# A change to a kernel

A Trainium2 kernel in raw Bass. Each change is traced through the code before it is run; then its result is given, and at the end why.

## The inputs

From the reference program:

~~~python
kernel_name = 'mk_flamingo_gated_d4_seqx_r8_7754f0'
~~~

The reference program's inputs, by name, type and shape:

~~~text
x: float32 [8, 56, 256]
ctx_2048: float32 [8, 1500, 256]
itok_BxS_0_1023: int32 [8, 56]
mask_BxS2_bk0: bool [8, 1500]
mask_BxSxS2_ff0: float32 [8, 56, 1500]
g_xattn: float32 [4]
g_ffn: float32 [4]
L0_xattn_norm_w: float32 [256]
L0_xattn_wq: float32 [256, 256]
L0_xattn_wk: float32 [256, 256]
L0_xattn_wv: float32 [256, 256]
L0_xattn_wo: float32 [256, 256]
L0_xattn_wg: float32 [256, 256]
L0_ffn_gate_w: float32 [16, 256]
L0_ffn_w1: float32 [16, 352, 256]
L0_ffn_w2: float32 [16, 256, 176]
L0_ffn_shared_w1: float32 [704, 256]
L0_ffn_shared_w2: float32 [256, 352]
L1_xattn_W_kvc: float32 [256, 64]
L1_xattn_W_dq: float32 [256, 96]
L1_xattn_W_uq: float32 [96, 2048]
L1_xattn_W_qr: float32 [96, 1024]
L1_xattn_W_uk: float32 [64, 2048]
L1_xattn_W_kr: float32 [64, 64]
L1_xattn_W_uv: float32 [64, 2048]
L1_xattn_W_o: float32 [2048, 256]
L1_ffn_w_router: float32 [256, 16]
L1_ffn_we1: float32 [16, 256, 128]
L1_ffn_we3: float32 [16, 256, 128]
L1_ffn_we2: float32 [16, 128, 256]
L1_ffn_ws1: float32 [256, 512]
L1_ffn_ws3: float32 [256, 512]
L1_ffn_ws2: float32 [512, 256]
L2_xattn_wq: float32 [256, 256]
L2_xattn_bq: float32 [256]
L2_xattn_wk: float32 [256, 256]
L2_xattn_bk: float32 [256]
L2_xattn_wv: float32 [256, 256]
L2_xattn_bv: float32 [256]
L2_xattn_wo: float32 [256, 256]
L2_xattn_bo: float32 [256]
L2_ffn_router_gate: float32 [8, 256]
L2_ffn_expert_gate_up: float32 [8, 256, 256]
L2_ffn_expert_down: float32 [8, 128, 256]
L3_xattn_W_fc: float32 [256, 256]
L3_xattn_b_fc: float32 [256]
L3_xattn_W_q: float32 [256, 256]
L3_xattn_b_q: float32 [256]
L3_xattn_W_k: float32 [256, 256]
L3_xattn_b_k: float32 [256]
L3_xattn_W_v: float32 [256, 256, 1, 1]
L3_xattn_b_v: float32 [256]
L3_ffn_router_w: float32 [256, 8]
L3_ffn_gate_up_w: float32 [8, 256, 256]
L3_ffn_down_w: float32 [8, 128, 256]
L3_ffn_shared_gate_w: float32 [256, 128]
L3_ffn_shared_up_w: float32 [256, 128]
L3_ffn_shared_down_w: float32 [128, 256]
~~~

## The kernel

This version passes the check below. Parts that the changes do not touch are left out, as marked.

~~~python
import numpy as np
from contextlib import ExitStack
import concourse.bass as bass
from concourse import mybir
NSUB = 8
NB, NQ, QP = 8, 56, 64
TT, D, KT = 4, 256, 2
NTOK = NB * QP
NCTX, CH, NCH = 1500, 500, 3
CT, NCT = 125, 12
NH, NP, HD = 16, 8, 16
NEG = -1.0e30
MOE = [dict(I=96, U=36, E=16, K=6, per=2), dict(I=128, U=20, E=16, K=4, per=1),
       dict(I=128, U=8, E=8, K=2, per=1), dict(I=128, U=9, E=8, K=2, per=1)]
MOE_BASE = [0, 36, 56, 64]
LOOK, NW = 8, 9
GT, NG = 8, 7
GW = GT * NW
WB = NQ * NW
GR, NGT = 126, 4
R, QC, HDL = 64, 96, 128
SCALE1 = float(1.0 / np.sqrt(192.0).astype(np.float32))
def flamingo_kernel(nc, A, out):
# ... lines 24 to 27 left out
    with ctx:
        def sb(name, shape, dt=F32):
            return ctx.enter_context(nc.sbuf_tensor(name, shape, dt))
        sems = {}
        def sem(name):
            if name not in sems:
                sems[name] = ctx.enter_context(nc.semaphore(name))
            return sems[name]
# ... lines 36 to 39 left out
        tmp = sb("tmp", [128, TT, D])
        hT = sb("hT", [128, KT, NTOK])
        qT = sb("qT", [128, KT, NTOK])
        oT = sb("oT", [128, KT, NTOK])
        ident = sb("ident", [128, 128])
# ... lines 45 to 52 left out
        lg = sb("lg", [128, 10, TT, 16])
# ... lines 54 to 59 left out
        w3 = w0[:, 0:4]
        gw = sb("gw", [128, 4, KT, 16])
        wu = sb("wu", [128, 4, KT, 2 * 128])
        wd = sb("wd", [128, 4, D])
        ws = sb("ws", [128, 3, 2, KT, D], F32R)
        same_place = ctx.enter_context(ExitStack())
        SUP = same_place.enter_context(nc.sbuf_tensor("SUP", [128, 2, KT, NCTX], F32R))
        C = same_place.enter_context(nc.sbuf_tensor("C", [128, 2, KT, NCTX], F32R))
        K = same_place.enter_context(nc.sbuf_tensor("K", [128, 2, KT, NCTX], F32R))
        Qb = same_place.enter_context(nc.sbuf_tensor("Qb", [128, 2, KT, 8 * QP], F32R))
        same_place.close()
        maskf = same_place.enter_context(nc.sbuf_tensor("maskf", [128, 2, NCTX], F32))
# ... lines 72 to 79 stand in the diff
        qlo = oT
        sup_f = h[:, :, :].rearrange("p t d -> p (t d)")[:, 0:2 * CH].rearrange("p (r n) -> p r n", r=2)
        mx = sb("mx", [128, 4, 4])
        nm = sb("nm", [128, 4])
        rsum = sb("rsum", [128, 2, NP])
        rinv = sb("rinv", [128, 2, NP])
        oTs = sb("oTs", [128, 2, D])
        meanT = sb("meanT", [128, KT, NB])
        segf = sb("segf", [128, NB * NQ])
        seg = qT[:, 0, 0:NB * NQ].bitcast(I32)
# ... lines 90 to 98 left out
        wuqT = kflat[:, 0:1536].rearrange("p (h n) -> p h n", h=16)
        wukT = kflat[:, 1536:2560].rearrange("p (h n) -> p h n", h=16)
        wuvT = kflat[:, 2560:3584].rearrange("p (h n) -> p h n", h=16)
        wqr2 = kflat[0:QC, 3584:4608].rearrange("p (h n) -> p h n", h=16)
        wdq = kflat[:, 4608:4800].rearrange("p (k n) -> p k n", k=2)
        wkvc = kflat[:, 4800:4928].rearrange("p (k n) -> p k n", k=2)
        wkr = kflat[0:R, 4928:5056]
        wstk = kflat[:, 5056:5120]
        blk = kflat[:, 5120:5192]
        jrow = kflat[:, 5192:5201]
        kvm = kflat[:, 5201:5705]
        wo1 = win[:, 6000:10096].rearrange("p (h n) -> p h n", h=16)
        ocT = win[:, 6000:10096].rearrange("p (h n) -> p h n", h=8)
        wcomb = win[0:QC, 10096:12144].rearrange("p (h n) -> p h n", h=16)
# ... lines 113 to 119 left out
        qeff = area[:, 0:8192].rearrange("p (b h q) -> p b h q", b=NB, h=16)
        madd = [area[:, 8192:8192 + WB], sflat[:, 2520:2520 + WB]]
        kvn = [y[0:GW].rearrange("p k n -> p (k n)")[:, 0:896].rearrange("p (g c) -> p g c", g=NG)
               for y in (oT[:, :, :], h[:, :, :])]
        PT1 = qT[0:GW, :, :].rearrange("p k n -> p (k n)")[:, 0:896].rearrange("p (g c) -> p g c", g=NG)
        aflat = acc[:, :, :].rearrange("p t d -> p (t d)")
        kid, valid = aflat[:, 0:504], aflat[:, 504:1008]
        cosq = tmp[:, 0:2, :].rearrange("p t d -> p (t d)")
        sinq = tmp[:, 2:4, :].rearrange("p t d -> p (t d)")
# ... lines 129 to 138 stand in the diff
            return y.rearrange("p (b q) -> p b q", q=QP)[:, :, 0:NQ]
        ATT = {0: 0, 2: 1, 3: 2}
        NPROJ = {0: 12, 2: 12, 3: 18}
        PB = (0, 1, 2, 7)
# ... lines 143 to 145 left out
        def _(pool):
            def split_weights(m, src):
                n = 2 * split_count[0]
                nc.gpsimd.tensor_copy(ws[:, m, 0, :, :], src).then_inc(sem("ws_split"), 1)
                pool.wait_ge(sem("ws_split"), n + 1)
                nc.gpsimd.tensor_tensor(ws[:, m, 1, :, :], src, ws[:, m, 0, :, :].bitcast(F32), ALU.subtract
                                        ).then_inc(sem("ws_split"), 1)
                split_count[0] += 1
            split_count = [0]
            def context_rest(l, b):
                for j in range(4):
                    pool.wait_ge(sem("ctx_hi"), b * 4 + (32 * ATT[l] + j + 1))
                    pool.sem_inc(sem("waits_met"), 1)
                    o, c0 = j // 2, NCTX // 2 * (j % 2)
                    nc.gpsimd.tensor_tensor(C[:, 1, o, c0:c0 + NCTX // 2], ctxT[:, o, c0:c0 + NCTX // 2],
                                            C[:, 0, o, c0:c0 + NCTX // 2].bitcast(F32), ALU.subtract).then_inc(sem("ctx_lo"), 1)
            def support_rest(b):
                for g in range(FIRST):
                    pool.wait_ge(sem("k_lo"), b * 12 + (96 + g + 1))
                    pool.sem_inc(sem("waits_met"), 1)
# ... lines 166 to 184 stand in the diff
            def masks(b, bi):
                by9 = lambda y: y.rearrange("p (t j) -> p t j", j=NW)
                by72 = lambda y: y.rearrange("p (g n) -> p g n", g=NG)
                G_ = nc.gpsimd
                def step(k, ins):
                    ins.then_inc(sem("mask1_step"), 1)
                    pool.wait_ge(sem("mask1_step"), b * 7 + k)
                    pool.sem_inc(sem("waits_met"), 1)
                pool.wait_ge(sem("p1_taken"), b + 1)
                pool.sem_inc(sem("waits_met"), 1)
                step(1, G_.tensor_tensor(by9(kid), segf[:, bass.ds(b * NQ, NQ)].rearrange("p (t o) -> p t o", o=1).broadcast_to([128, NQ, NW]),
                                         jrow.rearrange("p (o j) -> p o j", o=1).broadcast_to([128, NQ, NW]), ALU.subtract))
# ... lines 197 to 203 left out
                G_.tensor_scalar(anyv[:, bi, 1, :], anyv[:, bi, 0, :], -1.0, 1.0, ALU.mult, ALU.add).then_inc(sem("mask1_made"), 1)
            with pool.Fori(0, NB // 2) as i:
                for bi in range(2):
# ... lines 207 to 210 left out
                    pool.sem_inc(sem("waits_met"), 1)
                    for t in range(NGT):
                        pool.indirect_dma_start(out=G[:, bi, t, :], out_offset=None, in_=A["ctxrows"],
# ... lines 214 to 217 left out
            if NSUB > 3:
                pool.wait_ge(sem("sub_done"), 3)
                pool.dma_start(w2, A["w2"]).then_inc(sem("w2_in"), 16)
                nc.gpsimd.memset(maskf[:, :, :], 0.0).then_inc(sem("mask_cleared"), 1)
# ... lines 222 to 241 stand in the diff
                a = ATT[l]
                sp.wait_ge(sem("ctx_lo"), b * 4 + (32 * a + 4))
                sp.sem_inc(sem("waits_met"), 1)
                if l == 0:
                    sp.wait_ge(sem("mean_done"), b * 2 + 2)
                    sp.sem_inc(sem("waits_met"), 1)
                sp.dma_start(ctxT, A["ctxT"][b]).then_inc(sem("ctx_in"), 16)
            sp.wait_ge(sem("x_cleared"), 1)
            for b in range(NB):
                sp.dma_start(x[QP * (b % 2):QP * (b % 2) + NQ, b // 2, :], A["x"][b]).then_inc(sem("x_in"), 16)
            load_context(0, 0)
            for dst, name in ((ident[:, :], "ident"), (turned_ident[:, :], "turned_ident"), (headmask[:, :], "headmask"), (cols[:, :], "cols"),
                              (w2n[:, :, :], "w2n"), (w0[:, :, :, :], "w0"), (gw[:, :, :, :], "gw")):
                sp.dma_start(dst, A[name]).then_inc(sem("const_in"), 16)
            sp.dma_start(tg[:, :], A["gates"].partition_broadcast(128)).then_inc(sem("const_in"), 16)
            sp.dma_start(seg, A["seg"].partition_broadcast(128)).then_inc(sem("const_in"), 16)
            sp.dma_start(gseg[0:GR, :], A["gseg"]).then_inc(sem("const_in"), 16)
            sp.dma_start(gidx[0:GR, 1:3, :], A["gconst"]).then_inc(sem("const_in"), 16)
            for r in range(3):
                sp.dma_start(rows[:, r, :], A["rows"][r].partition_broadcast(128)).then_inc(sem("const_in"), 16)
            def attention_loads(l):
                def load_mask(i, bi):
                    b = i * 2 + bi
                    if l == 0:
                        sp.wait_ge(sem("mask_used"), b + 1)
                        sp.sem_inc(sem("waits_met"), 1)
                        sp.dma_start(maskraw[:, bi, :], A["mask0"][b].partition_broadcast(128)).then_inc(sem(f"mask_in{bi}"), 16)
                    if l == 2:
                        sp.wait_ge(sem("mask_cleared"), 1)
                        sp.wait_ge(sem("mask_used"), b + (8 + 1))
                        sp.sem_inc(sem("waits_met"), 1)
                        for half in range(2):
                            sp.dma_start(maskf[QP * half:QP * half + NQ, bi, :], A["mask2"][b]).then_inc(sem(f"mask_in{bi}"), 16)
# ... lines 275 to 277 left out
                with sp.Fori(1, NB // 2) as i:
                    for bi in range(2):
                        load_context(l, i * 2 + bi)
                        load_mask(i, bi)
# ... lines 282 to 297 stand in the diff
                    for u in range(U - 1):
                        probabilities(u)
# ... lines 300 to 306 stand in the diff
                l = s // 2
# ... lines 308 to 313 stand in the diff
                    mixture_loads(l)
            sp.wait_ge(sem("sub_done"), NSUB)
            for b in range(NB):
                sp.dma_start(out[b], x[QP * (b % 2):QP * (b % 2) + NQ, b // 2, :]).then_inc(sem("stored"), 16)
            sp.wait_ge(sem("stored"), 16 * NB)
        @block.tensor
        def _(pe):
            n_tr = [0]
            def tokens_to_T(src):
                for k in range(KT):
                    for t in range(TT):
# ... lines 325 to 331 left out
                pe.wait_ge(sem("tr_dve"), n)
            def three_passes(out, w, x, k, first, last):
                for j, (wi, xi) in enumerate(((0, 0), (0, 1), (1, 0))):
                    ins = nc.tensor.matmul(out, w(wi, k), x(xi, k), start=first and j == 0, stop=last and j == 2)
                return ins
            def attention(l, part):
# ... lines 338 to 365 left out
                def project_rest(B, before):
                    src = C
                    if l == 3:
                        pe.wait_ge(sem("sup_lo"), B * 6 + 8)
                        features(B, FIRST, 0, SUP, before, PB)
                        src = SUP
# ... lines 372 to 451 left out
                with pe.Fori(0, NB // 2 - 1) as i:
                    batch(i * 2, True)
                    batch(i * 2 + 1, True)
                batch(NB - 2, True)
                batch(NB - 1, False)
            def mixture(l):
                I, U, base, E = MOE[l]["I"], MOE[l]["U"], MOE_BASE[l], MOE[l]["E"]
# ... lines 459 to 511 stand in the diff
                    last = nc.tensor.matmul(P[hh // 8][0:QC, 64 * (hh % 8):64 * (hh % 8) + 64], wuqT[:, hh, :],
                                            wukT[:, hh, :], start=True, stop=True)
                for hh in range(NH):
                    r, hp = 64 * (hh % 2), hh // 2
                    last = nc.tensor.matmul(P[2 + hp // 2][r:r + 64, D * (hp % 2):D * (hp % 2) + D], wuvT[:, hh, :],
                                            wo1[:, hh, :], start=True, stop=True)
            def window():
                wait_T()
                for k in range(KT):
                    last = nc.tensor.matmul(P[6][0:QC, :], wdq[:, k, :], hT[:, k, :], start=k == 0, stop=k == 1)
# ... lines 522 to 550 left out
                def key_terms(b, bi):
                    pe.wait_ge(sem("kv_sb"), b + 1)
                    nc.tensor.matmul(P[1][:, 0:WB], wkr, keff[bi][0:R, :], start=True, stop=True).then_inc(sem("kr_psum"), 1)
# ... lines 554 to 557 left out
                def rotate(b):
                    pe.wait_ge(sem("prod_sb"), b + 1)
                    nc.tensor.matmul(P[0][64:128, 0:WB], wstk, prod, start=True, stop=True).then_inc(sem("krs_psum"), 1)
# ... lines 561 to 615 left out
            for s in range(NSUB):
                l = s // 2
                if s % 2 == 0 and l in ATT:
                    if l:
                        pe.wait_ge(sem("acc_done"), MOE_BASE[l] + 2)
# ... lines 621 to 633 left out
                src = hT
                if l == 3:
# ... lines 636 to 643 left out
                    src = oT
# ... lines 645 to 677 left out
        def _(act):
            n_tr = [0]
            def transposed(dst, scale=1.0):
                n_tr[0] += 1
                act.wait_ge(sem("tr_psum"), n_tr[0])
                nc.scalar.activation(dst[:, 0, :], P[6][:, :], ACT.Copy, scale=scale).then_inc(sem("tr_act"), 1)
            def root(dst, src, n):
                act.wait_ge(sem("var_ready"), n)
                nc.scalar.activation(dst, src, ACT.Sqrt).then_inc(sem("std_ready"), 1)
# ... lines 687 to 694 left out
            def attention(l, part):
# ... lines 696 to 699 left out
                def leads(B, g, banks=PB):
                    for o in range(KT):
                        for c in range(NCH):
                            act.wait_ge(sem("proj_done"), B * NPROJ[l] + (pd + g + 1))
                            src = P[banks[g % len(banks)]][:, 0:CH]
# ... lines 705 to 707 left out
                            elif l == 0:
                                nc.scalar.activation(K[:, 0, o, CH * c:CH * c + CH], src, ACT.Copy).then_inc(sem("k_hi"), 1)
# ... lines 710 to 752 left out
                with act.Fori(0, NB // 2 - 1) as i:
# ... lines 754 to 757 left out
            def mixture(l):
                I, U, base = MOE[l]["I"], MOE[l]["U"], MOE_BASE[l]
                act.wait_ge(sem("lg_ready"), l + 1)
                if l < 3:
# ... lines 762 to 776 stand in the diff
                nc.scalar.activation(mkv[0:R, :], P[7][0:R, 0:NB], ACT.Copy, scale=1.0 / NCTX)
                for j in range(2):
                    last = nc.scalar.activation(wcomb[:, 8 * j:8 * j + 8, 0:R],
                                                P[j][0:QC, :].rearrange("p (h n) -> p h n", h=8), ACT.Copy)
                last.then_inc(sem("pre1_act"), 1)
                for hh in range(NH):
                    act.wait_ge(sem("qh_psum"), hh + 1)
                    nc.scalar.activation(qeff[0:64, :, hh, :], P[hh % 4][0:64, :].rearrange("p (b q) -> p b q", b=NB),
                                         ACT.Copy).then_inc(sem("qn_taken"), 1)
                act.wait_ge(sem("qr_taken"), NH)
                def take_rows(b, bi):
                    act.wait_ge(sem("g_turned"), b + (2 + 1))
                    nc.scalar.activation(gT[:, 0, :], P[0][:, 0:WB], ACT.Copy)
                    nc.scalar.activation(csT, P[2][:, 0:WB], ACT.Copy).then_inc(sem("g_act"), 1)
                def take_queries(b, bi):
                    nc.scalar.activation(qb1[bi], qeff[:, bass.ds(b, 1), :, :].rearrange("p b h q -> p q (b h)"),
                                         ACT.Copy).then_inc(sem("qb1_sb"), 1)
                def take_keys(b, bi):
                    act.wait_ge(sem("kvn_psum"), b + 1)
                    src = P[2][0:GW, 0:NG * R].rearrange("p (g n) -> p g n", g=NG)
# ... lines 797 to 799 left out
                    nc.scalar.activation(keff[bi][64:128, :], P[0][64:128, 0:WB], ACT.Copy).then_inc(sem("keff_sb"), 1)
                def batch(i, bi, more):
# ... lines 802 to 805 left out
                    nc.scalar.activation(P1, P1, ACT.Exp, scale=SCALE1).then_inc(sem("e1_sb"), 1)
# ... lines 807 to 826 left out
            for s in range(NSUB):
# ... lines 828 to 832 left out
                    attention(l, "first")
                root(sm[:, 1, :], sm[:, 0, :], nr)
                if s == 0:
                    nr += 1
# ... lines 837 to 842 stand in the diff
                    continue
                if l == 1:
                    window()
                    continue
# ... lines 847 to 860 left out
        def _(dve):
            steps, n_tr, n_root, signals = [0], [0], [0], [0]
            V = nc.vector
            def step(ins):
                steps[0] += 1
                ins.then_inc(sem("dve_step"), 1)
                dve.wait_ge(sem("dve_step"), steps[0])
            def signal(name, n=1):
                signals[0] += 1
                V.memset(flags[:, signals[0]:signals[0] + 1], 0.0).then_inc(sem(name), n)
            def wide(col, n):
                return col.rearrange("p (t o) -> p t o", o=1).broadcast_to([128, TT, n])
            def transposed(dst, scale=None):
                n_tr[0] += 1
                dve.wait_ge(sem("tr_psum"), n_tr[0])
                if scale is None:
                    V.tensor_copy(dst[:, 1, :], P[7][:, :]).then_inc(sem("tr_dve"), 1)
                else:
                    V.tensor_scalar(dst[:, 1, :], P[7][:, :], scale, None, ALU.mult).then_inc(sem("tr_dve"), 1)
            def inverse_root():
                n_root[0] += 1
                V.tensor_scalar(sm[:, 0, :], sm[:, 0, :], 1.0, None, ALU.mult).then_inc(sem("var_ready"), 1)
# ... lines 883 to 903 left out
            def residual(g, y):
                V.scalar_tensor_tensor(x[:, :, :].rearrange("p t d -> p (t d)"), y, tg[:, g:g + 1],
                                       x[:, :, :].rearrange("p t d -> p (t d)"), ALU.mult, ALU.add
                                       ).then_inc(sem("sub_done"), 1)
                dve.wait_ge(sem("sub_done"), (2 * g + 1) if g < 4 else 2 * (g - 4) + 2)
            def attention(l, part):
# ... lines 910 to 913 left out
                def queries(B):
                    for e, src in enumerate((qT, qlo)):
                        for k in range(KT):
                            V.tensor_tensor(Qb[:, e, k, :].rearrange("p (e q) -> p e q", e=8),
                                            src[:, k, bass.ds(B * QP, QP)].rearrange("p (o q) -> p o q", o=1).broadcast_to([128, 8, QP]),
                                            headmask[:, :].rearrange("p (e o) -> p e o", o=1).broadcast_to([128, 8, QP]),
                                            ALU.mult).then_inc(sem("qb_ready"), 1)
                def rests(B, g, banks=PB):
                    for o in range(KT):
                        for c in range(NCH):
                            dve.wait_ge(sem("k_hi"), B * pa + (na + g + 1))
                            src = P[banks[g % len(banks)]][:, 0:CH]
                            lead, rest = (K[:, e, o, CH * c:CH * c + CH] for e in range(2))
# ... lines 927 to 952 left out
                def maxima(n, B, bi, p):
                    r = p % 4
                    dve.wait_ge(sem("t_done"), n * 3 + 9)
                    for c in range(NCH):
                        dve.wait_ge(sem("s_done"), n * 3 + (c + 1))
                        dve.sem_inc(sem("waits_met"), 1)
# ... lines 959 to 968 left out
                def turned(n, p):
                    dve.wait_ge(sem("pv_done"), n + 1)
                    dve.wait_ge(sem("t_done"), n * 3 + (12 + 2))
                    V.tensor_copy(real(PT[0:CT, p % 2, 1, :]), real(P[TURN[1]][0:CT, :])).then_inc(sem("pt_dve"), 1)
                def normalise(B, i, bi):
# ... lines 974 to 979 left out
                    for e in range(2):
                        src = P[5][QP * e:QP * e + QP, 0:D].rearrange("q (p c) -> q p c", c=32)[:, :, HD * e:HD * e + HD]
                        dst = onat[QP * bi:QP * bi + QP, bass.ds(i, 1), :].rearrange("q o (p c) -> q (o p) c", c=32)[:, :, HD * e:HD * e + HD]
# ... lines 983 to 1021 left out
                with dve.Fori(0, NB // 2 - 1) as i:
# ... lines 1023 to 1027 left out
            def routing(l):
                E, K, U, per = (MOE[l][k] for k in ("E", "K", "U", "per"))
                def L(j):
                    return lg[:, j, :, 0:E]
# ... lines 1032 to 1038 stand in the diff
                    dve.wait_ge(sem("lg_exp"), l + 1)
                    step(V.tensor_reduce(s4(9), L(2), AX.X, ALU.add))
                    step(V.reciprocal(s4(10), s4(9)))
                    step(V.tensor_tensor(L(0), L(2), wide(s4(10), E), ALU.mult))
                else:
                    step(V.tensor_copy(L(0), src))
                    signal("lg_ready")
                for t in range(TT):
                    step(V.max(top8[:, t, :], lg[:, 0, t, 0:E]))
                step(V.tensor_tensor(L(3), L(0), top8[:, :, K - 1:K].broadcast_to([128, TT, E]), ALU.is_gt))
                step(V.tensor_tensor(L(4), L(0), top8[:, :, K - 1:K].broadcast_to([128, TT, E]), ALU.is_equal))
                step(V.tensor_reduce(s4(11), L(3), AX.X, ALU.add))
                step(V.tensor_scalar(s4(12), s4(11), -1.0, float(K), ALU.mult, ALU.add))
                step(V.memset(lg[:, 8, :, :], 1.0))
                for t in range(TT):
                    step(V.tensor_tensor_scan(lg[:, 5, t, 0:E], lg[:, 8, t, 0:E], lg[:, 4, t, 0:E], 0.0, ALU.mult, ALU.add))
                step(V.tensor_tensor(L(6), L(5), wide(s4(12), E), ALU.is_le))
                step(V.tensor_tensor(L(6), L(6), L(4), ALU.mult))
                step(V.tensor_tensor(L(6), L(6), L(3), ALU.add))
                if l == 3:
                    dve.wait_ge(sem("lg_exp"), 4)
# ... lines 1060 to 1066 stand in the diff
                    step(V.tensor_reduce(s4(13), L(9), AX.X, ALU.add))
                    step(V.reciprocal(s4(14), s4(13)))
                    step(V.tensor_tensor(L(9), L(9), wide(s4(14), E), ALU.mult))
                    if l == 1:
                        step(V.tensor_scalar(L(9), L(9), K / (K + 1.0), None, ALU.mult))
                step(V.memset(cw[:, :, :], 1.0 / (K + 1.0) if l == 1 else 1.0))
                for r in range(per):
                    dst = cw[:, :, 0:per * E].rearrange("p t (e r) -> p t e r", r=per)[:, :, :, r]
                    last = V.tensor_copy(dst, L(9))
                last.then_inc(sem("cw_ready"), 1)
# ... lines 1077 to 1098 stand in the diff
                    dve.wait_ge(sem("acc_done"), u + (base + 2))
                    for t in range(TT):
# ... lines 1101 to 1126 stand in the diff
                step(V.tensor_copy(segf[:, :], seg))
                step(V.tensor_copy(gidx[0:GR, 0, :], gseg[0:GR, :]))
                step(V.tensor_tensor(gidx[0:GR, 0, :], gidx[0:GR, 0, :], gidx[0:GR, 1, :], ALU.subtract))
                step(V.tensor_scalar(gidx[0:GR, 0, :], gidx[0:GR, 0, :], 0.0, NCTX - 1.0, ALU.max, ALU.min))
# ... lines 1131 to 1133 left out
            def window():
# ... lines 1135 to 1137 left out
                V.memset(ocT[:, :, :].rearrange("p h (b q) -> p h b q", q=QP)[:, :, :, NQ:QP], 0.0).then_inc(sem("pre1_dve"), 1)
                for hh in range(NH):
                    dve.wait_ge(sem("qh_psum"), hh + 1)
                    dst = qeff[64:128, :, hh, :]
# ... lines 1142 to 1144 left out
                    V.tensor_tensor(dst, dst, b8(rope2[64:128, :]), ALU.add).then_inc(sem("qr_taken"), 1)
# ... lines 1146 to 1150 left out
                def compressed_keys(b, bi):
                    dve.wait_ge(sem("kv_psum"), b + 1)
                    dve.wait_ge(sem("mask1_made"), b + 1)
                    V.tensor_tensor(by9(kvm)[0:R], by9(P[0][0:R, 0:WB]), anyv[0:R, bi, 0, :].rearrange("p (t o) -> p t o", o=1).broadcast_to([R, NQ, NW]),
                                    ALU.mult).then_inc(sem("kvm_made"), 1)
                    dve.wait_ge(sem("kvm_made"), b + 1)
                    V.scalar_tensor_tensor(by9(keff[bi])[0:R], anyv[0:R, bi, 1, :].rearrange("p (t o) -> p t o", o=1).broadcast_to([R, NQ, NW]),
                                           mkv[0:R, bass.ds(b, 1)], by9(kvm)[0:R], ALU.mult, ALU.add).then_inc(sem("kv_sb"), 1)
                def rotations(b):
                    dve.wait_ge(sem("kr_psum"), b + 1)
                    dve.wait_ge(sem("g_act"), b + 1)
                    V.tensor_tensor(prod, P[1][:, 0:WB], csT, ALU.mult).then_inc(sem("prod_sb"), 1)
                def batch(i, bi, more):
# ... lines 1164 to 1171 left out
                    V.tensor_tensor(by72(P1), by72(P1), bc(sm1[:, 0, :]), ALU.subtract).then_inc(sem("s1_sb"), 1)
# ... lines 1173 to 1177 left out
                    V.tensor_tensor(by72(P1), by72(P1), bc(sm1[:, 2, :]), ALU.mult).then_inc(sem("p1_sb"), 1)
# ... lines 1179 to 1182 left out
                    for e in range(2):
                        for j, m in ((0, 4), (1, 3)):
                            src = P[6 + j][64 * e:64 * e + 64, 0:128 * m].rearrange("p (t h x) -> p h t x", h=8, x=2)[:, :, :, e]
# ... lines 1186 to 1202 left out
            signal("t_done", 12)
            signal("pv_done", 2)
            signal("ctx_lo", 4)
            signal("mean_done", 2)
            signal("sup_lo", 2)
            signal("g_turned", 2)
            signal("mask_used", 2)
            signal("down_done", 4)
            signal("act_ready", 2)
            signal("acc_done", 2)
            signal("pt_act", 2)
# ... lines 1214 to 1220 stand in the diff
            dve.wait_ge(sem("w2T_psum"), 1)
            for m in range(2):
                step(V.tensor_copy(w2T[:, 2 * m:2 * m + 2, :].rearrange("p k d -> p (k d)"), P[6 + m][:, :]))
            dve.wait_ge(sem("x_in"), 16 * NB)
            for s in range(NSUB):
                l = s // 2
                layer_norm()
                if s == 0:
                    for t in range(TT):
                        step(V.tensor_tensor_reduce(tmp[:, t, :], h[:, t, :], h[:, t, :], 1.0, 0.0, ALU.mult, ALU.add,
# ... lines 1231 to 1290 left out
def _consts():
# ... lines 1292 to 1295 left out
    half = R // 2
# ... lines 1297 to 1314 left out
def kernel(**inputs):
# ... lines 1316 to 1340 left out
    gate = [a["L0_ffn_gate_w"].T, a["L1_ffn_w_router"], a["L2_ffn_router_gate"].T, a["L3_ffn_router_w"]]
# ... lines 1342 to 1355 left out
    def ups(gate_w, up_w):
# ... lines 1357 to 1378 left out
    A = {k[3:]: nc.dram_tensor(k, w.shape, mybir.dt.from_np(w.dtype), kind="ExternalInput").ap()
         for k, w in arrays.items()}
    A["prT"] = nc.dram_tensor("prT", (8, NTOK), mybir.dt.float32, kind="Internal").ap()
# ... lines 1382 to 1385 left out
~~~

## The check

Each version is built for the chip and then run in the instruction-level simulator with its race detector on. The run must end, and the outputs must be finite and agree with the reference within bounds. A version can fail by a data race, a semaphore race, a deadlock, NaN or inf, wrong values, a read of memory that it has not written, or a refusal by the build. The simulator fills memory that was never written with NaN and refuses most reads of bytes that still belong to an earlier tile.

## Change 1, to the kernel above

~~~diff
--- before.py
+++ after.py
@@ -72,8 +72,17 @@
         maskraw = same_place.enter_context(nc.sbuf_tensor("maskraw", [128, 2, NCTX // 4], I32))
         same_place.close()
         win = sb("win", [128, 3 * 2 * KT * NCTX + 2 * KT * 8 * QP])
+        same_place.enter_context(nc.sbuf_tensor("below_mixture", [128, KT * NCTX], F32))
+        mix = lambda name, shape, dt: same_place.enter_context(nc.sbuf_tensor(name, shape, dt))
+        hs = mix("hs", [128, 2, KT, NB * NQ], F32R)
+        act_b = mix("act_b", [128, 2, 2, NTOK], F32R)
+        wus = mix("wus", [128, 2, 2, KT, 2 * 128], F32R)
+        wds = mix("wds", [128, 2, 2, D], F32R)
+        sg = mix("sg", [128, 2, NB * NQ], F32)
+        pb = mix("pb", [128, 2, NB * NQ], F32)
+        same_place.close()
+        area = sb("area", [128, KT * NCTX + 2 * NCTX + 2 * NCH * 512])
         v = sb("v", [128, NCT, D])
-        area = sb("area", [128, KT * NCTX + 2 * NCTX + 2 * NCH * 512])
         ctxT = area[:, 0:KT * NCTX].rearrange("p (k n) -> p k n", k=KT)
         Sb = area[:, 2 * NCTX:4 * NCTX].rearrange("p (r n) -> p r n", r=2)
         PT = area[:, 4 * NCTX:].rearrange("p (r g n) -> p r g n", r=2, g=NCH)
@@ -129,10 +138,7 @@
         rope2 = h[:, 0:2, :].rearrange("p t d -> p (t d)")
         tflat = tmp[:, :, :].rearrange("p t d -> p (t d)")
         keff = [tflat[:, WB * j:WB * j + WB] for j in range(2)]
-        sg = Sb[:, 0, 0:1024].rearrange("p (k n) -> p k n", k=2)
-        act_b = Sb[:, 1, 0:1024].rearrange("p (k n) -> p k n", k=2)
-        pb = PT[:, 0, 0:2, :]
-        xin = area[:, 4 * NCTX + 1024:4 * NCTX + 3072].rearrange("p (a k n) -> p a k n", a=2, k=2)
+        upb = tmp[:, 0:2, :].rearrange("p t d -> p (t d)")[:, 0:NB * NQ]
         P = [ctx.enter_context(nc.psum_tensor(f"P{i}", [128, 512], F32)) for i in range(8)]
         block = ctx.enter_context(nc.Block())
         def real(y):
@@ -166,19 +172,36 @@
                     o, c = g // NCH, g % NCH
                     nc.gpsimd.tensor_tensor(SUP[:, 1, o, CH * c:CH * c + CH], sup_f[:, g % 2, :],
                                             SUP[:, 0, o, CH * c:CH * c + CH].bitcast(F32), ALU.subtract).then_inc(sem("sup_lo"), 1)
+            def split_units(l):
+                I, U, base = MOE[l]["I"], MOE[l]["U"], MOE_BASE[l]
+                def part(n, lead, rest, src, done):
+                    nc.gpsimd.tensor_copy(lead, src).then_inc(sem("unit_step"), 1)
+                    pool.wait_ge(sem("unit_step"), n)
+                    pool.sem_inc(sem("waits_met"), 1)
+                    nc.gpsimd.tensor_tensor(rest, src, lead.bitcast(F32), ALU.subtract).then_inc(sem(done), 1)
+                def unit(q, u, i):
+                    k = q % 2
+                    pool.wait_ge(sem(f"w_in{q}"), i * 32 + 32 * (base // 4 + 1))
+                    pool.wait_ge(sem("gu_done"), u * 2 + (2 * base + 2))
+                    pool.sem_inc(sem("waits_met"), 1)
+                    part(u * 2 + (2 * base + 1), wus[:, k, 0, :, 0:2 * I], wus[:, k, 1, :, 0:2 * I], wu[:, q, :, 0:2 * I], "up_split")
+                    pool.wait_ge(sem("down_done"), u + (base + 3))
+                    pool.sem_inc(sem("waits_met"), 1)
+                    part(u * 2 + (2 * base + 2), wds[0:I, k, 0, :], wds[0:I, k, 1, :], wd[0:I, q, :], "down_split")
+                pool.wait_ge(sem("sub_done"), 2 * l + 1)
+                with pool.Fori(0, U // 4) as i:
+                    for q in range(4):
+                        unit(q, i * 4 + q, i)
+                if U % 4:
+                    unit(0, U - 1, U // 4)
             pool.wait_ge(sem("const_in"), 16 * 14)
             split_weights(0, w0[:, 1])
             split_weights(1, w0[:, 2])
             context_rest(0, 0)
             with pool.Fori(1, NB) as b:
                 context_rest(0, b)
-            pool.wait_ge(sem("sub_done"), 1)
-            for dst, name in ((wuqT, "wuqT"), (wukT, "wukT"), (wuvT, "wuvT"), (wqr2, "wqr2"), (wdq, "wdq"),
-                              (wkvc, "wkvc"), (wkr, "wkr"), (wstk, "wstk"), (blk, "blk"), (wo1, "wo1"),
-                              (wcomb[:, :, 64:128], "wqr"), (cosq[64:128, :], "cosq"), (sinq[64:128, :], "sinq")):
-                pool.dma_start(dst, A[name]).then_inc(sem("w1_in"), 16)
-            pool.dma_start(w3, A["w3"]).then_inc(sem("w1_in"), 16)
-            pool.dma_start(jrow, A["jrow"].partition_broadcast(128)).then_inc(sem("w1_in"), 16)
+            if NSUB > 1:
+                split_units(0)
             pool.wait_ge(sem("rows_ready"), 1)
             pool.wait_ge(sem("w1_in"), 16 * 15)
             pool.wait_ge(sem("sub_done"), 2)
@@ -222,20 +245,27 @@
                 pool.wait_ge(sem("w2_in"), 16)
                 split_weights(0, w2[:, 0])
                 split_weights(1, w2[:, 1])
+                if NSUB > 4:
+                    context_rest(2, 0)
+                split_units(1)
             if NSUB > 4:
-                context_rest(2, 0)
                 with pool.Fori(1, NB) as b:
                     context_rest(2, b)
+            if NSUB > 5:
+                pool.wait_ge(sem("sub_done"), 5)
+                if NSUB > 6:
+                    split_weights(2, w3[:, 0])
+                    split_weights(0, w3[:, 2])
+                    split_weights(1, w3[:, 3])
+                    context_rest(3, 0)
+                split_units(2)
             if NSUB > 6:
-                pool.wait_ge(sem("sub_done"), 5)
-                split_weights(2, w3[:, 0])
-                split_weights(0, w3[:, 2])
-                split_weights(1, w3[:, 3])
-                context_rest(3, 0)
                 support_rest(0)
                 with pool.Fori(1, NB) as b:
                     context_rest(3, b)
                     support_rest(b)
+            if NSUB > 7:
+                split_units(3)
         @block.sync
         def _(sp):
             def load_context(l, b):
@@ -282,16 +312,25 @@
             def mixture_loads(l):
                 I, U, base = MOE[l]["I"], MOE[l]["U"], MOE_BASE[l]
                 def unit(q, u):
-                    sp.wait_ge(sem("down_done"), u + (base + 1))
+                    sp.wait_ge(sem("down_split"), u + (base + 1))
                     sp.sem_inc(sem("waits_met"), 1)
                     sp.dma_start(wu[:, q, :, 0:2 * I], A[f"up{l}"][u]).then_inc(sem(f"w_in{q}"), 16)
                     sp.dma_start(wd[0:I, q, :], A[f"down{l}"][u]).then_inc(sem(f"w_in{q}"), 16)
                 def probabilities(u):
-                    sp.wait_ge(sem("xin_ready"), u + 1)
-                    sp.dma_start(pb[:, u % 2, :], A["prT"][u].partition_broadcast(128)).then_inc(sem(f"pb_in{u % 2}"), 16)
+                    sp.wait_ge(sem("pb_used"), u + 1)
+                    sp.dma_start(pb[:, u % 2, :].rearrange("p (b q) -> p b q", q=NQ),
+                                 A["prT"][u].rearrange("(b q) -> b q", q=QP)[:, 0:NQ].partition_broadcast(128)
+                                 ).then_inc(sem(f"pb_in{u % 2}"), 16)
+                for q in range(4):
+                    unit(q, q)
+                if l == 0:
+                    for dst, name in ((wuqT, "wuqT"), (wukT, "wukT"), (wuvT, "wuvT"), (wqr2, "wqr2"), (wdq, "wdq"),
+                                      (wkvc, "wkvc"), (wkr, "wkr"), (wstk, "wstk"), (blk, "blk"), (wo1, "wo1"),
+                                      (wcomb[:, :, 64:128], "wqr"), (cosq[64:128, :], "cosq"), (sinq[64:128, :], "sinq")):
+                        sp.dma_start(dst, A[name]).then_inc(sem("w1_in"), 16)
+                    sp.dma_start(w3, A["w3"]).then_inc(sem("w1_in"), 16)
+                    sp.dma_start(jrow, A["jrow"].partition_broadcast(128)).then_inc(sem("w1_in"), 16)
                 if l == 3:
-                    for u in range(4):
-                        unit(u, u)
                     sp.wait_ge(sem("prT_sb"), 1)
                     sp.dma_start(A["prT"], qT[0:8, 0, :]).then_inc(sem("prT_out"), 16)
                     sp.wait_ge(sem("prT_out"), 16)
@@ -300,7 +339,7 @@
                         if 2 <= u < U - 2:
                             unit((u + 2) % 4, u + 2)
                     return
-                with sp.Fori(0, U // 4) as i:
+                with sp.Fori(1, U // 4) as i:
                     for q in range(4):
                         unit(q, i * 4 + q)
             for s in range(NSUB):
@@ -308,6 +347,8 @@
                 if s % 2 == 0 and l in ATT:
                     attention_loads(l)
                 elif s % 2:
+                    if l == 0:
+                        sp.wait_ge(sem("sub_done"), 1)
                     if s + 1 < NSUB and l + 1 in ATT:
                         sp.wait_ge(sem("sub_done"), 2 * l + 1)
                         load_context(l + 1, 0)
@@ -459,53 +500,47 @@
                 wait_T()
                 for t in range(TT):
                     for k in range(KT):
-                        last = nc.tensor.matmul(P[7][:, 16 * t:16 * t + E], hT[:, k, 128 * t:128 * t + 128],
+                        last = nc.tensor.matmul(P[5][:, 16 * t:16 * t + E], hT[:, k, 128 * t:128 * t + 128],
                                                 gw[:, l, k, 0:E], start=k == 0, stop=k == 1)
                 last.then_inc(sem("logits"), 1)
                 if l == 3:
                     pe.wait_ge(sem("cw_ready"), 4)
                     for t in range(TT):
-                        last = nc.tensor.transpose(P[6][0:8, 128 * t:128 * t + 128], lg[:, 9, t, 0:8], ident[:, :])
+                        last = nc.tensor.transpose(P[4][0:8, 128 * t:128 * t + 128], lg[:, 9, t, 0:8], ident[:, :])
                     last.then_inc(sem("prT_psum"), 1)
-                def up(q, u, i, xin_used):
-                    k = q % 2
-                    pe.wait_ge(sem(f"w_in{q}"), i * 32 + 32 * (base // 4 + 1))
-                    pe.wait_ge(sem("act_ready"), u + (base + 1))
-                    if xin_used:
-                        pe.wait_ge(sem("xin_ready"), u + 3)
-                    rhs = xin[:, k] if xin_used else hT
+                pe.wait_ge(sem("hs_ready"), 2 * l + 2)
+                def up(k, u):
+                    pe.wait_ge(sem("up_split"), u + (base + 1))
+                    pe.wait_ge(sem("gu_taken"), u + (base + 1))
                     for half in range(2):
                         for kk in range(KT):
-                            last = nc.tensor.matmul(P[k + 2 * half][0:I, 0:NB * NQ], wu[:, q, kk, I * half:I * half + I],
-                                                    real(rhs[:, kk, :]), start=kk == 0, stop=kk == 1)
+                            last = three_passes(P[k + 2 * half][0:I, 0:NB * NQ],
+                                                lambda wi, kk: wus[:, k, wi, kk, I * half:I * half + I],
+                                                lambda xi, kk: hs[:, xi, kk, :], kk, kk == 0, kk == 1)
                         last.then_inc(sem("gu_done"), 1)
-                def down(q, u):
-                    k = q % 2
+                def down(k, u):
                     pe.wait_ge(sem("act_ready"), u + (base + 3))
+                    pe.wait_ge(sem("down_split"), u + (base + 5))
                     pe.wait_ge(sem("acc_done"), u + (base + 1))
                     for t in range(TT):
-                        last = nc.tensor.matmul(P[4 + 2 * k + t // 2][:, D * (t % 2):D * (t % 2) + D],
-                                                act_b[0:I, k, 128 * t:128 * t + 128], wd[0:I, q, :],
-                                                start=True, stop=True)
+                        last = three_passes(P[4 + 2 * k + t // 2][:, D * (t % 2):D * (t % 2) + D],
+                                            lambda ai, t: act_b[0:I, k, ai, 128 * t:128 * t + 128],
+                                            lambda wi, t: wds[0:I, k, wi, :], t, True, True)
                     last.then_inc(sem("down_done"), 1)
-                if l == 3:
-                    up(0, 0, 0, True)
-                    for u in range(1, U):
-                        up(u % 4, u, u // 4, u < U - 1)
-                        down((u - 1) % 4, u - 1)
-                    down((U - 1) % 4, U - 1)
-                    return
-                up(0, 0, 0, False)
-                with pe.Fori(0, U // 4 - 1) as i:
-                    for q in range(4):
-                        up((q + 1) % 4, i * 4 + (q + 1), i + (q + 1) // 4, False)
-                        down(q, i * 4 + q)
-                for q in range(4):
-                    if q < 3:
-                        up(q + 1, U - 3 + q, U // 4 - 1, False)
-                    down(q, U - 4 + q)
+                up(0, 0)
+                if U > 12:
+                    with pe.Fori(0, U // 2 - 1) as i:
+                        up(1, i * 2 + 1)
+                        down(0, i * 2)
+                        up(0, i * 2 + 2)
+                        down(1, i * 2 + 1)
+                for u in range(U - 2 if U > 12 else 0, U):
+                    if u + 1 < U:
+                        up((u + 1) % 2, u + 1)
+                    down(u % 2, u)
             def absorbed_weights():
                 pe.wait_ge(sem("act_ready"), MOE_BASE[1] + 2)
+                pe.wait_ge(sem("w1_in"), 16 * 15)
                 pe.wait_ge(sem("acc_done"), MOE_BASE[1] + 1)
                 pe.wait_ge(sem("w1_in"), 16 * 15)
                 for hh in range(NH):
@@ -762,15 +797,29 @@
                     nc.scalar.activation(lg[:, 2, :, :], lg[:, 1, :, :], ACT.Exp).then_inc(sem("lg_exp"), 1)
                 else:
                     nc.scalar.activation(lg[:, 2, :, 0:8], lg[:, 0, :, 0:8], ACT.Sigmoid).then_inc(sem("lg_exp"), 1)
-                def unit(k, u):
-                    act.wait_ge(sem("gu_done"), u * 2 + (2 * base + 1))
+                def silu(k, u):
                     act.wait_ge(sem("act_ready"), u + (base + 1))
-                    nc.scalar.activation(sg[0:I, k, 0:NB * NQ], P[k][0:I, 0:NB * NQ], ACT.Silu).then_inc(sem("silu_done"), 1)
-                with act.Fori(0, U // 2) as i:
-                    unit(0, i * 2)
-                    unit(1, i * 2 + 1)
-                if U % 2:
-                    unit(0, U - 1)
+                    if l == 3 and u < U - 1:
+                        act.wait_ge(sem("gate_scaled"), u + 1)
+                        src = sg[0:I, k, :]
+                    else:
+                        act.wait_ge(sem("gu_done"), u * 2 + (2 * base + 5))
+                        src = P[k][0:I, 0:NB * NQ]
+                    nc.scalar.activation(sg[0:I, k, :], src, ACT.Silu).then_inc(sem("silu_done"), 1)
+                def lead(k, u):
+                    act.wait_ge(sem("down_done"), u + (base + 3))
+                    act.wait_ge(sem("gu_taken"), u + (base + 3))
+                    nc.scalar.activation(real(act_b[0:I, k, 0, :]), sg[0:I, k, :].rearrange("p (b q) -> p b q", q=NQ), ACT.Copy
+                                         ).then_inc(sem("act_hi"), 1)
+                if U > 12:
+                    with act.Fori(0, U // 2) as i:
+                        for k in range(2):
+                            silu(k, i * 2 + k)
+                            lead(k, i * 2 + k)
+                else:
+                    for u in range(U):
+                        silu(u % 2, u)
+                        lead(u % 2, u)
             def window():
                 act.wait_ge(sem("pre1_psum"), 1)
                 nc.scalar.activation(qcT, P[6][0:QC, :], ACT.Copy)
@@ -837,6 +886,8 @@
                     root(sm[:, 1, :], sm[:, 0, :], nr)
                 transposed(hT, cols[:, 0:1] if s == 0 else 1.0)
                 if s % 2:
+                    nc.scalar.activation(hs[:, 0, 0, :].rearrange("p (b q) -> p b q", q=NQ), real(P[6][:, :]), ACT.Copy
+                                         ).then_inc(sem("hs_lead"), 1)
                     if s + 1 < NSUB and l + 1 in ATT:
                         first_context(l + 1)
                     mixture(l)
@@ -1032,7 +1083,7 @@
                 def s4(j):
                     return sm[:, j, :]
                 dve.wait_ge(sem("logits"), l + 1)
-                src = P[7][:, 0:64].rearrange("p (t e) -> p t e", t=TT)[:, :, 0:E]
+                src = P[5][:, 0:64].rearrange("p (t e) -> p t e", t=TT)[:, :, 0:E]
                 if l < 3:
                     step(V.tensor_reduce(s4(8), src, AX.X, ALU.max))
                     V.tensor_tensor(L(1), src, wide(s4(8), E), ALU.subtract).then_inc(sem("lg_ready"), 1)
@@ -1060,7 +1111,7 @@
                     V.tensor_tensor(L(9), L(6), L(2), ALU.mult).then_inc(sem("cw_ready"), 1)
                     step(V.memset(cw[:, :, :], 1.0))
                     dve.wait_ge(sem("prT_psum"), 1)
-                    V.tensor_copy(qT[0:8, 0, :], P[6][0:8, :]).then_inc(sem("prT_sb"), 1)
+                    V.tensor_copy(qT[0:8, 0, :], P[4][0:8, :]).then_inc(sem("prT_sb"), 1)
                     return
                 step(V.tensor_tensor(L(9), L(6), L(0), ALU.mult))
                 if l in (1, 2):
@@ -1077,22 +1128,37 @@
                 dve.wait_ge(sem("cw_ready"), l + 1)
             def mixture(l):
                 I, U, base = MOE[l]["I"], MOE[l]["U"], MOE_BASE[l]
+                by_batch = lambda y: y.rearrange("p (b q) -> p b q", q=NQ)
+                step(V.tensor_copy(by_batch(hs[:, 0, 1, :]), real(P[7][:, :])))
+                V.tensor_tensor(by_batch(hs[:, 1, 1, :]), real(P[7][:, :]), by_batch(hs[:, 0, 1, :].bitcast(F32)), ALU.subtract
+                                ).then_inc(sem("hs_ready"), 1)
+                dve.wait_ge(sem("hs_lead"), l + 1)
+                V.tensor_tensor(by_batch(hs[:, 1, 0, :]), real(P[6][:, :]), by_batch(hs[:, 0, 0, :].bitcast(F32)), ALU.subtract
+                                ).then_inc(sem("hs_ready"), 1)
                 V.memset(acc[:, :, :], 0.0)
                 for k in range(2):
-                    last = V.memset(act_b[:, k, :].rearrange("p (b q) -> p b q", q=QP)[:, :, NQ:QP], 0.0)
+                    for e in range(2):
+                        last = V.memset(act_b[:, k, e, :].rearrange("p (b q) -> p b q", q=QP)[:, :, NQ:QP].bitcast(F32), 0.0)
                 step(last)
                 routing(l)
-                def scaled_inputs(u):
-                    k = u % 2
+                def scale(k, u):
                     dve.wait_ge(sem(f"pb_in{k}"), 16 * (u // 2 + 1))
-                    V.tensor_tensor(xin[:, k], hT[:, :, :], pb[:, k, :].rearrange("p (o n) -> p o n", o=1).broadcast_to([128, KT, NTOK]),
-                                    ALU.mult).then_inc(sem("xin_ready"), 1)
-                def gate(k, u):
+                    dve.wait_ge(sem("gu_done"), u * 2 + (2 * base + 6))
+                    dve.wait_ge(sem("act_ready"), u + (base + 1))
+                    V.tensor_tensor(sg[0:I, k, :], P[k][0:I, 0:NB * NQ], pb[:, k, :], ALU.mult).then_inc(sem("gate_scaled"), 1)
+                    V.tensor_tensor(upb, P[2 + k][0:I, 0:NB * NQ], pb[:, k, :], ALU.mult).then_inc(sem("pb_used"), 1)
+                    dve.wait_ge(sem("pb_used"), u + 3)
+                def activate(k, u):
+                    if l == 3 and u < U - 1:
+                        scale(k, u)
+                        ups = upb
+                    else:
+                        dve.wait_ge(sem("gu_done"), u * 2 + (2 * base + 6))
+                        ups = P[2 + k][0:I, 0:NB * NQ]
                     dve.wait_ge(sem("silu_done"), u + (base + 1))
-                    dve.wait_ge(sem("gu_done"), u * 2 + (2 * base + 2))
-                    dve.wait_ge(sem("down_done"), u + (base + 3))
-                    by_batch = lambda y: y.rearrange("p (b q) -> p b q", q=NQ)
-                    V.tensor_tensor(real(act_b[0:I, k, :]), by_batch(sg[0:I, k, 0:NB * NQ]), by_batch(P[2 + k][0:I, 0:NB * NQ]), ALU.mult
+                    V.tensor_tensor(sg[0:I, k, :], sg[0:I, k, :], ups, ALU.mult).then_inc(sem("gu_taken"), 1)
+                    dve.wait_ge(sem("act_hi"), u + (base + 1))
+                    V.tensor_tensor(real(act_b[0:I, k, 1, :]), by_batch(sg[0:I, k, :]), real(act_b[0:I, k, 0, :].bitcast(F32)), ALU.subtract
                                     ).then_inc(sem("act_ready"), 1)
                 def accumulate(k, u):
                     dve.wait_ge(sem("down_done"), u + (base + 5))
@@ -1101,26 +1167,17 @@
                         last = V.scalar_tensor_tensor(acc[:, t, :], P[4 + 2 * k + t // 2][:, D * (t % 2):D * (t % 2) + D],
                                                       cw[:, t, bass.ds(u, 1)], acc[:, t, :], ALU.mult, ALU.add)
                     last.then_inc(sem("acc_done"), 1)
-                if l == 3:
-                    scaled_inputs(0)
-                    scaled_inputs(1)
-                    gate(0, 0)
-                    for u in range(1, U):
-                        if u < U - 2:
-                            scaled_inputs(u + 1)
-                        gate(u % 2, u)
-                        accumulate((u - 1) % 2, u - 1)
-                    accumulate((U - 1) % 2, U - 1)
-                else:
-                    gate(0, 0)
+                activate(0, 0)
+                if U > 12:
                     with dve.Fori(0, U // 2 - 1) as i:
-                        gate(1, i * 2 + 1)
+                        activate(1, i * 2 + 1)
                         accumulate(0, i * 2)
-                        gate(0, i * 2 + 2)
+                        activate(0, i * 2 + 2)
                         accumulate(1, i * 2 + 1)
-                    gate(1, U - 1)
-                    accumulate(0, U - 2)
-                    accumulate(1, U - 1)
+                for u in range(U - 2 if U > 12 else 0, U):
+                    if u + 1 < U:
+                        activate((u + 1) % 2, u + 1)
+                    accumulate(u % 2, u)
                 dve.wait_ge(sem("acc_done"), base + U + 2)
                 residual(4 + l, acc[:, :, :].rearrange("p t d -> p (t d)"))
             def gather_rows():
@@ -1214,7 +1271,10 @@
             for name in ("pt_dve", "o_taken", "keff_sb"):
                 signal(name)
             signal("p1_taken", 2)
-            signal("xin_ready", 2)
+            signal("pb_used", 2)
+            signal("gu_done", 4)
+            signal("gu_taken", 2)
+            signal("down_split", 4)
             dve.wait_ge(sem("const_in"), 16 * 14)
             gather_rows()
             fake_quantise(w2n).then_inc(sem("w2n_ready"), 1)
~~~

### Trace

1. Hunks in order.
- Allocation: `below_mixture`, `hs`, `act_b`, `wus`, `wds`, `sg`, `pb` are overlaid on `area` and `v`; `v` moves after `area`.
- Views: the old `sg`, `act_b`, `pb`, `xin` go; `upb` is a view of `tmp`.
- Pool: `split_units` is added, the 15 `w1_in` loads leave, and `context_rest(2,0)` and `(3,0)` stand before the splits.
- Sync: loads wait on `down_split`; `pb` loads drop the pad; `w1_in` loads arrive.
- Tensor: logits go to P5, `prT` to P4; `up` and `down` use three F32R passes.
- Scalar: `hs` lead, `silu`, `lead`.
- Vector: `hs` rest, `scale`, `activate`, new signals.

2. Layout, in fp32 words after `win`. `below_mixture` takes 0..3000, `hs` 1792 to 4792, `act_b` 2048 to 6840, `wus` 2048 to 8888, `wds` 1024 to 9912, `sg` 896 to 10808, `pb` 896 to 11704. `area` is 3000+3000+3072 = 9072 and `v` 3072, ending at 12144. The overlay lies within it, so peak space does not grow. `ctxT` is `area[:, 0:3000]`, exactly under `below_mixture`, so the next layer's context load misses the mixture buffers.

3. Can attention data in `v`, `Sb` or `PT` still be live when the pool writes `wus`? `pool.wait_ge(sem("sub_done"), 2 * l + 1)` holds it until the attention or window has ended. In the other direction, attention's first part on the tensor engine waits `acc_done` at `MOE_BASE[l] + 2`, which is the last accumulation of the preceding mixture. Writers of `v` fed by that projection come after it.

4. Up side, global unit g = base + u. `gu_done` begins at 4 and gains 2 per unit. Pool waits 2g+2, the value after unit g-2: g=0 needs 2 and g=2 needs 6 = 4+2. The scalar engine waits 2g+5 (gate half), the vector engine 2g+6. `gu_taken` begins at 2, and `up` waits g+1: g=2 needs 3, unit 0 taken. All bases are even, so slot parity carries across layers.

5. Are the initial counts distinguishable from the tensor engine's own? Its first `up` waits `hs_ready`, written by vector code after all signals; pool waits `sub_done` 1. The added increments thus follow the signals.

6. Down side. `down_split` begins at 4; a load of unit g waits g+1, the split of unit g-4. `down` waits g+5. Pool's `wds` write waits `down_done` g+3, unit g-2's down. `act_ready` g+3 and `acc_done` g+1 are consistent with starts of 2. At g=35: 36 loaded units, `w_in3` needs 8*32+32 = 288 = 9*32, matching one load before and eight in `sp.Fori(1, 9)`.

7. Within `part`, the rest reads the lead another instruction wrote. `unit_step` counts 2u+2base+1 and +2, exactly one per copy, and is waited before each subtract. The Trainium skill's GPSIMD page warns that consecutive Pool instructions are no barrier between cores; each core handles its own partitions in order, so completion of the last subtract also covers earlier reads of `wu`.

8. Activation, l < 3. `silu` waits `act_ready` g+1, so `sg` is free. The vector product waits `silu_done` g+1 and increments `gu_taken`. `lead` waits `gu_taken` g+3 and `down_done` g+3, so the product is finished and the `act_b` slot is free. The vector subtraction waits `act_hi` g+1, which also implies its own product completed.

9. `hs`: P6 is read by the scalar engine, then by the vector engine after `hs_lead` l+1; P7 only by the vector engine. The tensor engine writes only P5 and P4 until `hs_ready` 2l+2. The P7 lead is under `step`. No bank is shared at one time. P5 logits are consumed by routing before the vector program reaches any activation, and `down` waits for `act_ready`; P4's `prT` copy is likewise earlier.

10. Loops. For U=36 the tensor loop runs 17 trips: up 1, down 0, up 2, down 1, through up 34, down 33; the tail does up 35, down 34, down 35. Vector order is activate 1, accumulate 0, activate 2, accumulate 1. Could `down(2)` and `accumulate` block each other? It needs accumulate 0, which stands before activate 2. Pool's `down_split` of unit 2 needs down 0, which needs only earlier splits. For U=8 and U=9 the unrolled ranges cover each unit once; pool adds `unit(0, 8, 2)`, whose `w_in0` wait is 2*32+32*17 = 608 = 19*32, and 9+5+2+3 = 19 loads.

11. Layer 3. `pb_used` begins at 2; the `pb` load waits u+1, and `pb_in{k}` 16*(u//2+1). `scale` waits `act_ready` before overwriting `sg`, then increments `gate_scaled`; `silu` waits u+1 and works in place. Unit 8 skips scaling on both engines by `u < U - 1`. `upb` is reread after `pb_used` u+3. The product scaling after a linear matmul is algebraically the same. `probabilities(2)` needs scale 0 and unit 4's load follows it; scale 0 needs nothing of unit 4, so no cycle.

12. Moved `w1_in` loads: 13+2 = 15, matching `16 * 15`. Sync waits `sub_done` 1, the same gate pool had. Destinations lie in `win`, `w0` and `tmp`, none in the new overlay, and `upb` is first used in layer 3. The extra `w1_in` wait in `absorbed_weights` is redundant.

13. Pool order: `context_rest(2,0)` needs `ctx_hi`, made by `first_context` before the scalar mixture, and the context load follows `sub_done` 3. `support_rest(0)` now follows `split_units(2)`, which needs nothing of layer 3. No circular wait appears.

14. Numerics and legality. Each output's first pass starts and its last pass stops; two sequential groups in one down bank are permissible because the first is complete before the second clears bits. Outputs fit: 448 or 256 fp32. Pads of `act_b` are zeroed per layer. Unresolved by printed lines: the width of `flags` with three more signals, and whether the F32 view of the `act_b` memset suits a check on F32R operands. The verdict does not rest on either.

15. Weighing: no certain fault is found. The riskiest new access is the reuse of `v` and `area` by `wus` and `wds`, closed by `pool.wait_ge(sem("sub_done"), 2 * l + 1)` and the `acc_done` wait on the return. A pass is expected, with a build refusal as the chief remaining doubt.

Verdict before the run: it passes the check (chance of passing: 71 in 100).

### Result

The version passed the check.

## Why change 1 passed

A near version failed with a data race:

~~~text
PsumBankConflict: PSUM bank conflict (core 0): PE WRITE(P7) and the earlier DVE READ(P7) both use PSUM bank 7, partitions 0-31, and nothing orders them: the earlier instruction is DVE instruction #801 and engine PE is only synchronized with DVE instructions through #800.
Prior Instruction I-12867 : DVE TensorCopy out=[dt.float32r@hs_set+448:[[1792, 128], [1, 448]]] in=[dt.float32@P7_set:[[512, 128], [64, 8], [1, 56]]]  update:S[dve_step]++1
[cut]
~~~

From that version to this one:

~~~diff
--- before.py
+++ after.py
@@ -501,5 +501,5 @@
                 for t in range(TT):
                     for k in range(KT):
-                        last = nc.tensor.matmul(P[7][:, 16 * t:16 * t + E], hT[:, k, 128 * t:128 * t + 128],
+                        last = nc.tensor.matmul(P[5][:, 16 * t:16 * t + E], hT[:, k, 128 * t:128 * t + 128],
                                                 gw[:, l, k, 0:E], start=k == 0, stop=k == 1)
                 last.then_inc(sem("logits"), 1)
@@ -507,5 +507,5 @@
                     pe.wait_ge(sem("cw_ready"), 4)
                     for t in range(TT):
-                        last = nc.tensor.transpose(P[6][0:8, 128 * t:128 * t + 128], lg[:, 9, t, 0:8], ident[:, :])
+                        last = nc.tensor.transpose(P[4][0:8, 128 * t:128 * t + 128], lg[:, 9, t, 0:8], ident[:, :])
                     last.then_inc(sem("prT_psum"), 1)
                 pe.wait_ge(sem("hs_ready"), 2 * l + 2)
@@ -1084,5 +1084,5 @@
                     return sm[:, j, :]
                 dve.wait_ge(sem("logits"), l + 1)
-                src = P[7][:, 0:64].rearrange("p (t e) -> p t e", t=TT)[:, :, 0:E]
+                src = P[5][:, 0:64].rearrange("p (t e) -> p t e", t=TT)[:, :, 0:E]
                 if l < 3:
                     step(V.tensor_reduce(s4(8), src, AX.X, ALU.max))
@@ -1112,5 +1112,5 @@
                     step(V.memset(cw[:, :, :], 1.0))
                     dve.wait_ge(sem("prT_psum"), 1)
-                    V.tensor_copy(qT[0:8, 0, :], P[6][0:8, :]).then_inc(sem("prT_sb"), 1)
+                    V.tensor_copy(qT[0:8, 0, :], P[4][0:8, :]).then_inc(sem("prT_sb"), 1)
                     return
                 step(V.tensor_tensor(L(9), L(6), L(0), ALU.mult))
~~~

The place most easily broken is the logits matmul at the head of the tensor engine's `mixture`. The change adds new reads of the transposed PSUM: `step(V.tensor_copy(by_batch(hs[:, 0, 1, :]), real(P[7][:, :])))` and the subtraction after it. These follow the copy in `transposed` that raises `tr_dve`, so `wait_T()` (its end is printed as `pe.wait_ge(sem("tr_dve"), n)`) does not cover them. The wait that does, `pe.wait_ge(sem("hs_ready"), 2 * l + 2)`, stands after the logits.

In the near version those logits went to `P[7]`. The message names exactly this pair: PE WRITE(P7) against DVE instruction #801, I-12867, a TensorCopy into `hs_set`, with PE synchronized only through #800, likely the copy in `transposed`. The passing version writes `P[5]` and reads `src = P[5]`, so the bank is not shared.

The old kernel also had the logits in `P[7]`; there the copy behind `tr_dve` was the last printed read of that bank before them, so `wait_T()` sufficed. The rule, no two engines on one PSUM bank and quadrant unordered, is on the Trainium skill's PSUM page and in the message.

On a chip. No chip run of this version is shown, and a pass in the simulator leaves that open.

The trace in hindsight. The forecast was right. Step 9 decided it: "The tensor engine writes only P5 and P4 until `hs_ready` 2l+2", with the logits consumed by routing before `down` may write those banks.



Step 15 put the main risk in the overlay on `area` and `v`; the near run shows the narrow point was the bank treated in step 9. Step 3 on the writers of `v` and step 12 on destinations in `win` lean on left-out lines, `kflat` among them. The pass settles both doubts of step 14 for the build: `flags` has room for the signals, and the F32 memset over `act_b` is accepted.

To carry over. When a change adds a second read of a PSUM bank after the copy whose semaphore frees it, check every write to that bank that still waits only for the first copy.
